# A change to a kernel

A Trainium2 kernel in raw Bass. Each change is traced through the code before it is run; then its result is given, and at the end why.

## The inputs

From the reference program:

~~~python
kernel_name = 'mk_perceiver_d1_seqx_r2_a6c956'
~~~

The reference program's inputs, by name, type and shape:

~~~text
x: float32 [8, 64, 512]
ctx_1024: float32 [8, 1601, 512]
L0_xattn_Wq: float32 [512, 512]
L0_xattn_bq: float32 [512]
L0_xattn_Wk: float32 [512, 512]
L0_xattn_bk: float32 [512]
L0_xattn_Wv: float32 [512, 512]
L0_xattn_bv: float32 [512]
L0_xattn_ln_gamma: float32 [512]
L0_xattn_ln_beta: float32 [512]
L0_attn_q_weight: float32 [512, 16, 32]
L0_attn_v_weight: float32 [512, 16, 32]
L0_attn_out_w: float32 [512, 512]
L0_attn_out_b: float32 [512]
L0_ffn_w_q: float32 [512, 512]
L0_ffn_w_k: float32 [512, 512]
L0_ffn_w_gate: float32 [512, 64]
L0_ffn_value_experts: float32 [8, 8, 512, 64]
L0_ffn_output_experts: float32 [8, 8, 64, 512]
~~~

## The kernel

This version passes the check below. Parts that the changes do not touch are left out, as marked.

~~~python
from contextlib import ExitStack
from math import sqrt
import concourse.bass as bass
from concourse import mybir
F32 = mybir.dt.float32
F32R = mybir.dt.float32r
BF16 = mybir.dt.bfloat16
ALU = mybir.AluOpType
ACT = mybir.ActivationFunctionType
AX_X = mybir.AxisListType.X
P = 128
MASKED = -1e30
LN_EPS = 1e-5
def perceiver_block(nc, a, out):
    B, S, D = a["x"].shape
    T = a["ctx_1024"].shape[1]
    N = B * S
# ... lines 18 to 24 left out
    D1 = D // H1
    H2 = 8
    D2 = D // H2
    NE = 8
    NG = S // 16
    INV1 = 1.0 / sqrt(D1)
# ... lines 31 to 33 left out
    assert (N, D, KC, NT, CH, NG) == (512, 512, 4, 4, 3, 4) and 0 < REM < P
    with ExitStack() as ctx:
        def sb(name, shape, dt=F32):
            return ctx.enter_context(nc.sbuf_tensor(name, shape, dt))
        def sem(name):
            return ctx.enter_context(nc.semaphore(name))
# ... lines 40 to 42 left out
        xres = sb("xres", [P, NT, D])
        xn = sb("xn", [P, NT, D])
        qT = sb("qT", [P, KC, N])
        g32 = sb("g32", [P, KC, D])
        mb = sb("mb", [P, KC, D])
        wk = sb("wk", [P, KC, D])
        kv = sb("kv", [P, B, D])
        sx = sb("sx", [P, B, D])
        wvh = sb("wvh", [P, KC, D], F32R)
        wvl = sb("wvl", [P, KC, D], F32R)
        gh = sb("gh", [P, KC, D], F32R)
        gl = sb("gl", [P, KC, D], F32R)
        par = sb("par", [P, 3, D])
        psum_tmp = sb("psum_tmp", [P, D])
        bq = sb("bq", [P, KC])
        ident = sb("ident", [P, P])
        identb = sb("identb", [P, P], BF16)
        headmask = sb("headmask", [P, P])
        samepos = sb("samepos", [P, 8])
        apart = sb("apart", [P, 8])
        rowrec = sb("rowrec", [P, KC, 4 * NG])
        causal = sb("causal", [P, 4 * P], BF16)
        neghalf = sb("neghalf", [P, S])
        cb = sb("cb", [P, KC, P])
        scol = sb("scol", [P, KC, 4 * B])
        halves = sb("halves", [P, 48])
        hm4 = sb("hm4", [P, 4])
        which = sb("which", [P, 32])
        batch_of = sb("batch_of", [P, B])
        ones = sb("ones", [P, 1])
        blank = sb("blank", [P, D], BF16)
        expo = sb("expo", [P, NT])
        stats = sb("stats", [P, NT, 6])
        mv = sb("mv", [P, NT, 2])
# ... lines 77 to 91 left out
        wg_raw = raw[:, 8, :].rearrange("p (k n) -> p k n", n=P)
        wg_hi = hi[:, 8, :].rearrange("p (k n) -> p k n", n=P)
        wg_lo = lo[:, 8, :].rearrange("p (k n) -> p k n", n=P)
        sxf = sx[:, :, :].rearrange("p b d -> p (b d)")
        vv = sxf[:, 0:NG * H1 * (D1 + 1)].rearrange("p (g h d) -> p g h d", g=NG, h=H1)
# ... lines 97 to 100 left out
        o_buf = [mb, qT]
        gm_rows = nc.dram_tensor("gm_rows", [H2 * NE, N], F32).ap()
        ering = sxf[:, 2112:2112 + 2 * D].rearrange("p (r n) -> p r n", r=2)
        gateT = sxf[:, 3136:3136 + N]
        gsc = raw[:, 11, :].rearrange("p (r n) -> p r n", r=2)
        gates = gsc[:, 0, :]
        gsel = gsc[:, 1, :]
        gm = sxf[:, 3648:3648 + NT * H2 * NE]
        tie = sb("tie", [P, NT * H2 * NE])
        gmax = sb("gmax", [P, NT * H2])
        ps = ctx.enter_context(nc.psum_tensor("ps", [P, 8, 512], F32))
        acc, mir = ps[:, 0:3, :], ps[:, 3:6, :]
        bank = [ps[:, n, :] for n in range(8)]
        ld_x, ld_qv, ld_wq, ld_wv, ld_wk, ld_par, ld_beta = (sem(s) for s in ("ld_x", "ld_qv", "ld_wq", "ld_wv", "ld_wk", "ld_par", "ld_beta"))
        ld_ctx = [sem(f"ld_ctx{c}") for c in range(CH + 1)]
        ld_first, ld_second = sem("ld_first"), sem("ld_second")
        first_hi, first_lo = sem("first_hi"), sem("first_lo")
        ld_bk, ld_bv, ld_wv2, ld_wg = (sem(s) for s in ("ld_bk", "ld_bv", "ld_wv2", "ld_wg"))
        ld_w = [sem("ld_w0"), sem("ld_w1")]
        consts, bfconst, blank_set = sem("consts"), sem("bfconst"), sem("blank_set")
        c_mm, c_done, ld_bq = sem("c_mm"), sem("c_done"), sem("ld_bq")
        s_stats, s_aggr, s_var, s_rstd, s_norm = (
            [sem(f"{s}{n}") for n in range(4)] for s in ("s_stats", "s_aggr", "s_var", "s_rstd", "s_norm"))
        xT_mm, xT_hi, xT_lo = sem("xT_mm"), sem("xT_hi"), sem("xT_lo")
        w_hi, w_lo, wq_low = sem("w_hi"), sem("w_lo"), sem("wq_low")
        q_mm, q_done = sem("q_mm"), sem("q_done")
        ctx_hi, ctx_lo, ctx_sum, sum_out = (sem(s) for s in ("ctx_hi", "ctx_lo", "ctx_sum", "sum_out"))
        gram_mm, cr_act, cr_dve, g_up, mir_mm, g_add, gt_mm, gh_done, gl_done = (
            sem(s) for s in ("gram_mm", "cr_act", "cr_dve", "g_up", "mir_mm", "g_add", "gt_mm", "gh_done", "gl_done"))
        m_mm, m_done, kv_mm, kv_done = (sem(s) for s in ("m_mm", "m_done", "kv_mm", "kv_done"))
        half_ones, s_mm, srow_done, sT_mm, s_done, r_mm, pick_done = (
            sem(s) for s in ("half_ones", "s_mm", "srow_done", "sT_mm", "s_done", "r_mm", "pick_done"))
        bk_near, rk_near, rv_sum, right_near, rb_done, r2_mm, r2_dve, r2_act = (
            sem(s) for s in ("bk_near", "rk_near", "rv_sum", "right_near", "rb_done", "r2_mm", "r2_dve", "r2_act"))
        att_mm, y_done, xb_done, z_done, x1_done, ob_done = (
            sem(s) for s in ("att_mm", "y_done", "xb_done", "z_done", "x1_done", "ob_done"))
        qq_done, vv_mm, vv_done, samepos_done = (sem(s) for s in ("qq_done", "vv_mm", "vv_done", "samepos_done"))
        d_mm, d_add, d_exp, sqb_mm, row_done, d_rec, nv_mm, nv_done, vv_ones = (
            sem(s) for s in ("d_mm", "d_add", "d_exp", "sqb_mm", "row_done", "d_rec", "nv_mm", "nv_done", "vv_ones"))
        lg_mm, mx_done, nm_done, e_done, eT_mm, eT_done = (
            sem(s) for s in ("lg_mm", "mx_done", "nm_done", "e_done", "eT_mm", "eT_done"))
        pT_mm, pT_hi, pT_lo, op_mm, x2_done = (sem(s) for s in ("pT_mm", "pT_hi", "pT_lo", "op_mm", "x2_done"))
        k_done, wg_hi_done, wg_lo_done, gl_mm, gT_done, gl2_mm, ge_done, g_step, gm_done = (
            sem(s) for s in ("k_done", "wg_hi_done", "wg_lo_done", "gl_mm", "gT_done", "gl2_mm", "ge_done", "g_step", "gm_done"))
        gmT_mm, gmT_done, gm_stored = (sem(s) for s in ("gmT_mm", "gmT_done", "gm_stored"))
        ld_rep = [sem("ld_rep0"), sem("ld_rep1")]
        v_zero, v_mm, v_gated, v_added = (sem(s) for s in ("v_zero", "v_mm", "v_gated", "v_added"))
        e_rec, e_scaled, num_mm, oT_done = (sem(s) for s in ("e_rec", "e_scaled", "num_mm", "oT_done"))
        o_mul, o_hi, o_lo, out_mm, fin, st_out = (sem(s) for s in ("o_mul", "o_hi", "o_lo", "out_mm", "fin", "st_out"))
        block = ctx.enter_context(nc.Block())
        W_Q1, W_OUT, W_Q2, W_K2, W_VE, W_OE = 0, 1, 2, 3, 4, 4 + NE
# ... lines 152 to 154 left out
        def half(h):
            return slice(4 * h, 4 * h + 4)
        def parts(e):
            return NT * (e + 1) if e < 2 else 2 * NT + e - 1
        def of_tile(i):
            return slice(i * P, (i + 1) * P)
        def by_batch(t):
            return t.rearrange("p k (b q) -> p k b q", q=S)
        def vq_bank():
            return bank[7][:, 2 * P:3 * P]
        def num_tile(i):
            pair_of_banks = ps[:, 2 * (i // 2):2 * (i // 2) + 2, 2 * P * (i % 2):2 * P * (i % 2) + 2 * P]
            return pair_of_banks.rearrange("p b (k q) -> p k b q", q=S)
        def chunk(c):
            return (slice(ROWS * c, ROWS * c + ROWS), P) if c < CH else (slice(CH * ROWS, CH * ROWS + 1), REM)
# ... lines 170 to 189 left out
        def head_block(t, c, j):
            return t[D1 * j:D1 * j + D1, D1 * c:D1 * c + D1]
        def by_head_of(t):
            return t.rearrange("p (c j d) -> p c j d", j=4, d=D1)
        def spread_heads(t):
            return t[:, 0:P].rearrange("p (c d) -> p c d", d=D1).unsqueeze(2).broadcast_to([P, KC, 4, D1])
        near_heads = headmask[:, :].rearrange("p (j d) -> p j d", d=D1).unsqueeze(1).broadcast_to([P, KC, 4, D1])
# ... lines 197 to 201 left out
        def by_tile(t):
            return t.rearrange("p (c j d) -> p c j d", j=4, d=D1)
        def near4(rows):
            return hm4[rows, :].unsqueeze(1).unsqueeze(3).broadcast_to([rows.stop - rows.start, KC, 4, D1])
        def pair(n):
            return slice(2 * P * n, 2 * P * n + 2 * P)
        def near_heads_of(c):
            return kv[:, 2 * c:2 * c + 2, :].rearrange("p k n -> p (k n)")
        def near_bank(j):
            return (1, 2, 4, 5)[j]
        def num_bank(c, g):
            return ((0, 3), (6, 7), (4, 5), (1, 2))[c][g // 2]
        def num_heads(c):
            pairs = ps[:, 0:4:3, :] if c == 0 else ps[:, num_bank(c, 0):num_bank(c, 0) + 2, :]
            return pairs[:, :, 0:8 * (D1 + 1)].rearrange("p k (h d) -> p k h d", d=D1 + 1)
        def turn_bank(c):
            return bank[3 * (c % 2)]
# ... lines 219 to 229 left out
        def _(sp):
# ... lines 231 to 244 left out
            sp.dma_start(mb[:, :, :], blocks(a["WqT"])).then_inc(ld_wq, 16)
# ... lines 246 to 255 left out
            sp.dma_start(beta, a["beta"].rearrange("(o d) -> o d", o=1).broadcast_to([P, D])).then_inc(ld_beta, 16)
# ... lines 257 to 262 left out
            sp.dma_start(left[0:64, :], a["bk"].rearrange("(o d) -> o d", o=1).broadcast_to([64, D])).then_inc(ld_bk, 16)
            sp.dma_start(right, a["bv"].rearrange("(o d) -> o d", o=1).broadcast_to([P, D])).then_inc(ld_bv, 16)
# ... lines 265 to 267 left out
            for t, name in ((gamma, "gamma"), (out_b, "out_b")):
                sp.dma_start(t, a[name].rearrange("(o d) -> o d", o=1).broadcast_to([P, D])).then_inc(ld_par, 16)
# ... lines 270 to 273 left out
            sp.wait_ge(wg_hi_done, 1)
            sp.dma_start(wg_raw[:, :, 0:H2 * NE], blocks(a["wg"])).then_inc(ld_wg, 16)
# ... lines 276 to 283 left out
            def load_gates(e):
                rows = gm_rows.rearrange("(k hh e) n -> hh e k n", hh=2, e=NE)
                for hh in range(2):
                    sp.dma_start(gate_rep[e % 2][hh * D2:(hh + 1) * D2, :, :],
                                 rows[hh, e].unsqueeze(0).broadcast_to([D2, KC, N])).then_inc(ld_rep[e % 2], 16)
# ... lines 289 to 309 left out
        def _(pool):
            pool.memset(ident[:, :], 0.0).then_inc(consts, 1)
            pool.memset(identb[:, :], 0.0).then_inc(consts, 1)
            pool.memset(headmask[:, :], 1.0).then_inc(consts, 1)
            pool.memset(causal[:, :], 0.0).then_inc(consts, 1)
            pool.memset(ones[:, :], 1.0).then_inc(consts, 1)
# ... lines 316 to 318 left out
            pool.memset(expo[:, :], -0.5).then_inc(consts, 1)
            pool.memset(neghalf[:, :], -0.5).then_inc(consts, 1)
            tie4 = tie[:, :].rearrange("p (g e) -> p g e", e=NE)
            for e in range(NE):
                pool.memset(tie4[:, :, e], float(NE - e)).then_inc(consts, 1)
            pool.wait_ge(consts, 7 + NE)
            for m in (ident, identb):
                pool.affine_select(out=m[:, :], in_=m[:, :], compare_op=ALU.not_equal, fill=1.0, base=0,
                                   pattern=[[-1, P]], channel_multiplier=1).then_inc(consts, 1)
            hm = headmask[:, :].rearrange("p (h d) -> p h d", d=D1)
            pool.affine_select(out=hm, in_=hm, compare_op=ALU.is_ge, fill=0.0, base=0,
                               pattern=[[-D1, 4], [0, D1]], channel_multiplier=1).then_inc(consts, 1)
            pool.wait_ge(consts, 10 + NE)
            pool.affine_select(out=hm, in_=hm, compare_op=ALU.is_ge, fill=0.0, base=D1 - 1,
                               pattern=[[D1, 4], [0, D1]], channel_multiplier=-1).then_inc(consts, 1)
# ... lines 334 to 351 left out
                        pool.wait_ge(ctx_lo, b * 4 + c + 1)
                    pool.tensor_tensor(psum_tmp[0:k, :], (raw[:, 0, :] if t == 1 else psum_tmp[0:k, :]), raw[0:k, t, :],
                                       ALU.add).then_inc(ctx_sum, 1)
                    n += 1
            def masks():
                cz = causal[:, :].rearrange("p (r j) -> p r j", j=S)
                for n, (fill, base, step) in enumerate(((MASKED, -S, -1), (0.0, -S, 0), (MASKED, 0, -1))):
                    if n:
                        pool.wait_ge(bfconst, n)
                    pool.affine_select(out=cz, in_=cz, compare_op=ALU.is_ge, fill=fill, base=base,
                                       pattern=[[0, 2 * KC], [step, S]], channel_multiplier=1).then_inc(bfconst, 1)
            for i in range(NT):
                rstd_of(0, i)
            sums(0, True)
            with pool.Fori(1, B) as b:
                sums(b, False)
            masks()
            pool.wait_ge(s_norm[0], NT)
            pool.wait_ge(ld_beta, 16)
            pool.wait_ge(sum_out, B)
            for i in range(NT):
                pool.tensor_tensor(xres[:, i, :], xres[:, i, :], beta[:, :], ALU.add).then_inc(xb_done, 1)
            for i in range(3):
                rstd_of(1, i)
                rstd_of(2, i)
            def add_out_b(i):
                if i == 0:
                    pool.wait_ge(ld_par, 32)
                pool.wait_ge(s_norm[2], i + 1)
                pool.tensor_tensor(xres[:, i, :], xres[:, i, :], out_b[:, :], ALU.add).then_inc(ob_done, 1)
            for i in range(3):
                add_out_b(i)
            rstd_of(1, 3)
            rstd_of(2, 3)
            add_out_b(3)
            pool.wait_ge(kv_mm, B)
            pool.memset(wg_raw[:, :, H2 * NE:P], 0.0).then_inc(wg_hi_done, 1)
            for i in range(NT):
                rstd_of(3, i)
            pool.wait_ge(nv_mm, KC)
# ... lines 392 to 402 left out
        def _(act):
# ... lines 404 to 445 left out
            def m_copy(b, ms=range(KC)):
                for m in ms:
                    act.wait_ge(m_mm, b * 4 + m + 1)
                    act.activation(mb[:, m, :], bank[6 + m % 2][:, :], ACT.Copy).then_inc(m_done, 1)
# ... lines 450 to 454 left out
            act.activation(wvh[:, :, :], mb[:, :, :], ACT.Copy).then_inc(w_hi, 1)
# ... lines 456 to 488 left out
            def w_high(n, slot, count):
                act.wait_ge(ld_w[slot], 16 * count)
# ... lines 491 to 510 left out
            def group_spread(n):
                act.wait_ge(r2_mm, n + 1)
                src = group_bank(n).rearrange("p (m d) -> p m d", d=D1)
                dst = kv[:, groups[n][0]:groups[n][1], :].rearrange("p b (c j d) -> p (b c) j d", j=4, d=D1)
                for j in range(4):
                    act.activation(dst[:, :, j, :], src, ACT.Copy, scale=headmask[:, D1 * j:D1 * j + 1]).then_inc(r2_act, 1)
# ... lines 517 to 541 left out
            def nearness(c):
                act.wait_ge(d_add, 2 * c + 2)
                act.activation(near_heads_of(c), near_heads_of(c), ACT.Exp, scale=2.0 * INV1).then_inc(d_exp, 1)
            def values_out(g):
                act.wait_ge(vv_mm, g + 1)
                act.activation(vv[:, g, :, 0:D1], vv_bank(g)[:, :].rearrange("p (h d) -> p h d", d=D1), ACT.Copy,
                               scale=INV1).then_inc(vv_done, 1)
            def near_high(c):
                act.wait_ge(pT_mm, c + 1)
                act.activation(natural(wvh[:, c, :]), grouped(turn_bank(c)[:, :]), ACT.Copy).then_inc(pT_hi, 1)
# ... lines 552 to 555 left out
            w_high(W_Q2, 0, 2)
# ... lines 557 to 561 left out
            act.wait_ge(wg_hi_done, 1)
            act.activation(wg_hi, wg_raw, ACT.Copy).then_inc(wg_hi_done, 1)
# ... lines 564 to 567 left out
            def exps(u):
# ... lines 569 to 571 left out
                for s in range(H2):
                    act.activation(ering[:, u % 2, s * S:(s + 1) * S], bank[u % 2][:, s * S:(s + 1) * S], ACT.Exp,
# ... lines 574 to 615 left out
        def _(pe):
            def value_query_products():
                pe.wait_ge(ld_qv, 16)
                pe.wait_ge(ld_w[0], 16)
                for c in range(KC):
                    for k in range(KC):
                        for j in range(4):
                            cols = slice(c * P + D1 * j, c * P + D1 * j + D1)
                            mm = pe.matmul(head_block(vq_bank(), c, j), raw[:, k, cols], g32[:, k, cols], start=(k == 0), stop=(k == KC - 1),
                                           skip_group_check=True)
# ... lines 626 to 635 left out
            def first_transposes(part):
                if part == 0:
                    pe.wait_ge(consts, 11 + NE)
# ... lines 639 to 728 left out
            def g_transposes(b):
                pe.wait_ge(g_add, b * 5 + 5)
                for n, (row, col) in enumerate(((3, 0), (0, 1), (0, 2), (1, 2), (1, 3), (2, 3))):
                    mm = pe.transpose(mir[:, n // 4, (n % 4) * P:(n % 4 + 1) * P], g32[:, row, col * P:(col + 1) * P], ident[:, :])
                mm.then_inc(gt_mm, 1)
            def m_part(b, m, first):
# ... lines 735 to 744 left out
                for k in range(KC):
                    rows = slice(m * P, (m + 1) * P)
# ... lines 747 to 749 left out
            def kv_part(b, cs=range(KC)):
                if cs.start == 0:
                    pe.wait_ge(m_done, b * 4 + 4)
                for c in cs:
                    for k in range(KC):
                        for j in range(4):
                            cols = slice(c * P + D1 * j, c * P + D1 * j + D1)
                            mm = pe.matmul(head_block(bank[6], c, j), wk[:, k, cols], mb[:, k, cols],
# ... lines 758 to 760 left out
            def last_kv_part():
                b = B - 1
                for k in range(KC):
# ... lines 764 to 766 left out
                    for c in range(KC):
                        for j in range(4):
                            cols = slice(c * P + D1 * j, c * P + D1 * j + D1)
                            pe.matmul(head_block(bank[6], c, j), wk[:, k, cols], mb[:, k, cols],
                                      start=(k == 0 and c == 0), stop=False, skip_group_check=True)
                for c in range(KC):
                    for j in range(4):
                        cols = slice(c * P + D1 * j, c * P + D1 * j + D1)
                        mm = pe.matmul(head_block(bank[6], c, j), left[:, cols], right_of(b)[:, cols],
                                       start=False, stop=True, skip_group_check=True)
# ... lines 777 to 784 left out
            def run_in():
                pe.wait_ge(blank_set, 1)
# ... lines 787 to 812 left out
            def turn_sums():
                pe.wait_ge(srow_done, 1)
                for k in range(KC):
                    mm = pe.transpose(bank[7][:, k * P:(k + 1) * P], srow[:, k * P:(k + 1) * P], ident[:, :])
# ... lines 817 to 827 left out
            def group_corrections(n):
# ... lines 829 to 835 left out
                pe.matmul(group_bank(n), ident[:, :], kv[:, first:end, 0:P], start=True, stop=False, skip_group_check=True)
                pe.wait_ge(rb_done, end)
                at = group_bank(n).rearrange("p (b m) -> p b m", m=P)
                for c in range(KC):
                    for j in range(4):
                        cols = slice(c * P + D1 * j, c * P + D1 * j + D1)
                        mm = pe.matmul(at[D1 * j:D1 * j + D1, :, D1 * c:D1 * c + D1], left[:, cols], raw[:, 4 + first:4 + end, cols],
                                       start=False, stop=True, skip_group_check=True)
                mm.then_inc(r2_mm, 1)
            def attend(i):
# ... lines 846 to 857 left out
                for c in range(KC):
                    for b in (2 * i, 2 * i + 1):
                        cols = slice(c * P, (c + 1) * P)
                        p0 = S * (b % 2)
                        mm = pe.matmul(att_bank(i)[p0:p0 + S, cols], qT[:, c, b * S:(b + 1) * S], kv[:, b, cols],
# ... lines 863 to 883 left out
            def transposes_1(i):
                pe.wait_ge(s_norm[2], i + 1)
                for k in range(KC):
                    mm = pe.transpose(bank[xT_bank(1, k)][:, i * P:(i + 1) * P], xn[:, i, k * P:(k + 1) * P], ident[:, :])
                    if i % 2:
                        mm.then_inc(xT_mm, 1)
            def half_norms(c):
                pe.wait_ge(qq_done, c + 1)
                for g in range(NG):
                    col = c % 2 * NG * 4 + g
                    mm = pe.matmul(norm_bank(c)[:, col:col + 3 * NG + 1:NG], xn[:, c, g * P:(g + 1) * P],
                                   headmask[:, :].rearrange("p (h d) -> p h d", d=D1)[:, :, 0], start=True, stop=True)
                if c % 2:
                    mm.then_inc(sqb_mm, 1)
            def project_1(n, cs):
                for c in cs:
                    if n == 0:
                        pe.wait_ge(y_done, (3, 2, 0, 4)[c])
                    for k in range(KC):
                        if c == 0:
                            pe.wait_ge(xT_lo, KC + KC * n + k + 1)
                        cols = slice(c * P, (c + 1) * P)
# ... lines 906 to 926 left out
            def distances(p):
# ... lines 928 to 930 left out
                for cg in range(2):
                    for j in range(4):
                        row = slice(D1 * j, D1 * j + D1)
                        other = xn[row, 2 * p:2 * p + 2, :].rearrange("p c (g s n) -> p (c g) s n", s=2, n=S)[:, :, cg, :]
                        pe.matmul(ps[S * cg:S * cg + S, near_bank(j), :], neghalf[row, :], other, start=True, stop=False,
                                  skip_group_check=True)
                pe.wait_ge(q_done, KC + 2 * p + 2)
                for c in range(2):
                    for g in range(NG):
                        for cg in range(2):
                            tok = slice(g * P + S * cg, g * P + S * cg + S)
                            for j in range(4):
                                row = slice(D1 * j, D1 * j + D1)
                                dst = ps[S * cg:S * cg + S, near_bank(j), c * 2 * P + g * S:c * 2 * P + g * S + S]
                                mm = pe.matmul(dst, qT[row, 2 * p + c, tok], qT[row, 2 * p + c, tok], start=False, stop=True,
                                               skip_group_check=True)
                mm.then_inc(d_mm, 1)
            def head_values(g):
                if g < 2:
                    pe.wait_ge(qq_done, g + 3)
                if g == 2:
                    pe.wait_ge(row_done, 1)
                if g == 3:
                    pe.wait_ge(vv_done, 2)
                for c in range(KC):
# ... lines 956 to 984 stand in the diff
            project_1(1, range(3, KC))
            half_norms(2)
            head_values(0)
            half_norms(3)
            head_values(1)
# ... lines 990 to 1004 stand in the diff
                    pe.wait_ge(gmT_done, 1)
                else:
                    pe.wait_ge(eT_done, u - 1)
                for s in range(KC):
                    mm = pe.transpose(bank[2 + u % 2][:, s * P:(s + 1) * P], ering[:, u % 2, s * P:(s + 1) * P], ident[:, :])
                mm.then_inc(eT_mm, 1)
            def out_part(i, ks):
                for k in ks:
                    pe.wait_ge(pT_lo, k + 1)
                    rows = slice(i * P, (i + 1) * P)
                    mm = three(pe, out_bank(i)[:, :], wvh[:, k, rows], wvl[:, k, rows], hi[:, 4 + k, :], lo[:, 4 + k, :],
                               k == 0, k == KC - 1)
                if k == KC - 1:
# ... lines 1018 to 1020 left out
            turn_values(2)
            turn_values(3)
# ... lines 1023 to 1030 left out
            def turn_gates():
                pe.wait_ge(gT_done, 1)
                ne = H2 * NE
                for i in range(NT):
                    mm = pe.transpose(bank[1][:, i * ne:(i + 1) * ne], gateT[0:ne, i * P:(i + 1) * P], ident[0:ne, 0:ne])
                mm.then_inc(gl2_mm, 1)
            def queries(c, h):
                if h == 0:
                    pe.wait_ge(x2_done, c + 1)
                for k in range(KC):
                    if c == 0:
                        pe.wait_ge(xT_lo, pair_base(2, h) + k + 1)
                    cols = slice(c * P, (c + 1) * P)
# ... lines 1044 to 1047 left out
            def keys(c):
                for k in range(KC):
                    cols = slice(c * P, (c + 1) * P)
# ... lines 1051 to 1060 left out
            pe.wait_ge(wg_lo_done, 1)
            for k in range(KC):
                mm = three(pe, bank[0][:, :], wg_hi[:, k, :], wg_lo[:, k, :], gh[:, k, :], gl[:, k, :], k == 0, k == KC - 1)
# ... lines 1064 to 1071 left out
            def logits_2(i):
                if i == 0:
# ... lines 1074 to 1076 left out
                    pe.wait_ge(bfconst, 3)
                if i == 2:
                    pe.wait_ge(e_done, 2 * H2)
                pe.matmul(bank[i % 2][:, :], identb[:, :], causal[:, :], start=True, stop=False, skip_group_check=True)
            def logits_of_heads(i):
                for n in range(4):
                    if i == 0 and n == KC - 1:
                        pe.wait_ge(k_done, KC)
                    for b in range(2):
                        tok = slice(i * P + b * S, i * P + b * S + S)
                        for hh in range(2):
                            j = slice(D2 * hh, D2 * hh + D2)
                            mm = pe.matmul(bank[i % 2][j, n * P + b * S:n * P + b * S + S], qT[j, n, tok], mb[j, n, tok],
                                           start=False, stop=(n == 3 and b == 1), skip_group_check=True)
                mm.then_inc(lg_mm, 1)
            def turn_gm():
                pe.wait_ge(gm_done, 1)
                ne = H2 * NE
                for i in range(NT):
                    mm = pe.transpose(bank[2][0:ne, i * P:(i + 1) * P], gm[:, i * ne:(i + 1) * ne], ident[:, :])
                mm.then_inc(gmT_mm, 1)
            def value_block(e, i):
                if e:
                    pe.wait_ge(v_gated, e * NT + i - 3)
                for k in range(KC):
                    rows = slice(i * P, (i + 1) * P)
# ... lines 1103 to 1105 left out
            def weigh(i):
# ... lines 1107 to 1109 left out
                for n in range(4):
                    for b in range(2):
                        row = slice(b * S, b * S + S)
                        col = 2 * P * (i % 2) + n * S
                        for hh in range(2):
                            mm = pe.matmul(bank[2 * (i // 2) + b][hh * D2:(hh + 1) * D2, col:col + S], vals[row, i, 2 * n + hh, :],
                                           kv[row, i, n * P + hh * S:n * P + hh * S + S], start=True, stop=True, skip_group_check=True)
# ... lines 1117 to 1134 left out
            def output_products(e):
                pe.wait_ge(w_lo, e + (7 + NE))
                bh, bl = ((wvh, wvl), (gh, gl))[e % 2]
                for i in range(NT):
# ... lines 1139 to 1147 left out
                    for k in range(KC):
                        rows = slice(i * P, (i + 1) * P)
# ... lines 1150 to 1158 left out
        def _(dve):
# ... lines 1160 to 1166 left out
            def norm_back(n, i):
                src = xn if n == 1 else xres
                dve.wait_ge(s_rstd[n], i + 1)
                dve.tensor_scalar(xn[:, i, :], src[:, i, :], mv[:, i, 0:1], rstd[:, i:i + 1],
                                  ALU.subtract, ALU.mult).then_inc(s_norm[n], 1)
            def xT_low(n, ks=range(KC)):
                for k in ks:
                    dve.wait_ge(xT_hi, KC * (n + n // 2) + k + 1)
                    dve.tensor_tensor(gl[:, k, :], bank[xT_bank(n, k)][:, :], gh[:, k, :].bitcast(F32), ALU.subtract).then_inc(xT_lo, 1)
            def query_copy(k):
                dve.wait_ge(q_mm, k + 1)
                dve.tensor_scalar(qT[:, k, :], bank[6 + k % 2][:, :], bq[:, k:k + 1], INV1, ALU.add, ALU.mult).then_inc(q_done, 1)
            def ctx_low(b, c):
                r, k = chunk(c)
                dve.wait_ge(ctx_hi, b * 4 + c + 1)
                dve.tensor_tensor(lo[0:k, r, :], raw[0:k, r, :], hi[0:k, r, :].bitcast(F32), ALU.subtract).then_inc(ctx_lo, 1)
# ... lines 1183 to 1203 left out
            def gl_lower(b):
                dve.wait_ge(gh_done, b * 3 + 1)
                dve.tensor_tensor(lower(glf), mir[:, 0:2, :].rearrange("p m n -> p (m n)")[:, 0:6 * P].rearrange("p (m n) -> p m n", m=3),
                                  lower(ghf).bitcast(F32), ALU.subtract).then_inc(gl_done, 1)
            def gl_upper(b):
                dve.wait_ge(g_add, b * 5 + 5)
                dve.wait_ge(gh_done, b * 3 + 3)
                dve.tensor_tensor(upper(glf, 5 * P), upper(g32f, 5 * P), upper(ghf, 5 * P).bitcast(F32), ALU.subtract).then_inc(gl_done, 1)
                dve.tensor_tensor(last_block(glf), last_block(g32f), last_block(ghf).bitcast(F32), ALU.subtract).then_inc(gl_done, 1)
# ... lines 1213 to 1215 left out
            def kv_spread(b):
                dve.wait_ge(kv_mm, b + 1)
                dve.tensor_tensor(by_head_of(kv[:, b, :]), spread_heads(bank[6]), near_heads, ALU.mult).then_inc(kv_done, 1)
            def sum_copy(b):
                dve.wait_ge(ctx_sum, b * NADD + NADD)
                dve.tensor_scalar(sx[:, b, :], psum_tmp[:, :], 1.0, None, ALU.mult).then_inc(sum_out, 1)
            def first_low(c, t):
# ... lines 1223 to 1227 left out
                dve.tensor_tensor(lo[:, r, :], raw[:, r, :], hi[:, r, :].bitcast(F32), ALU.subtract
                                  ).then_inc(first_lo if t < ROWS - 1 else ctx_lo, 1)
            dve.memset(blank[:, :], 0.0).then_inc(blank_set, 1)
# ... lines 1231 to 1244 left out
            def wq_part(ks, done):
                dve.tensor_tensor(wvl[:, ks, :], mb[:, ks, :], wvh[:, ks, :].bitcast(F32), ALU.subtract).then_inc(done, 1)
            dve.wait_ge(w_hi, 1)
            wq_part(slice(0, 3), wq_low)
            xT_low(0, (2, 3))
            wq_part(slice(3, 4), w_lo)
# ... lines 1251 to 1261 left out
            dve.tensor_tensor(wvl[:, :, :], wv_raw, wvh[:, :, :].bitcast(F32), ALU.subtract).then_inc(w_lo, 1)
# ... lines 1263 to 1265 left out
            dve.tensor_tensor(gl[:, :, :], g32[:, :, :], gh[:, :, :].bitcast(F32), ALU.subtract).then_inc(gl_done, 3)
            dve.tensor_reduce(samepos[:, :], ident[:, :].rearrange("p (m q) -> p q m", q=8), AX_X, ALU.add).then_inc(samepos_done, 1)
            dve.wait_ge(samepos_done, 1)
            dve.tensor_scalar(apart[:, :], samepos[:, :], 1.0, -MASKED, ALU.subtract, ALU.mult).then_inc(samepos_done, 1)
            dve.tensor_reduce(hm4[:, :], ident[:, :].rearrange("p (n j) -> p j n", j=4), AX_X, ALU.add).then_inc(pick_done, 1)
            dve.tensor_reduce(which[:, :], ident[:, :].rearrange("p (n j) -> p n j", j=4), AX_X, ALU.add).then_inc(pick_done, 1)
# ... lines 1272 to 1294 left out
            def w_low(n, slot):
                dve.wait_ge(w_hi, n + 3)
                dve.tensor_tensor(lo[:, half(slot), :], raw[:, half(slot), :], hi[:, half(slot), :].bitcast(F32),
                                  ALU.subtract).then_inc(w_lo, 1)
# ... lines 1299 to 1302 left out
            top, low = slice(0, 64), slice(64, P)
            dve.tensor_tensor(by_tile(left[top, :]), by_tile(left[top, :]), near4(top), ALU.mult).then_inc(bk_near, 1)
            dve.wait_ge(r_mm, 1)
            dve.wait_ge(ld_bv, 16)
            dve.scalar_tensor_tensor(out=right[top, :], in0=right[top, :], scalar=0.5 * T, in1=bank[0][top, :],
                                     op0=ALU.mult, op1=ALU.add).then_inc(rv_sum, 1)
            dve.tensor_tensor(by_tile(left[low, :]), by_tile(bank[0][low, :]), near4(low), ALU.mult).then_inc(rk_near, 1)
            dve.wait_ge(rv_sum, 1)
            dve.wait_ge(pick_done, 3)
            dve.tensor_tensor(by_tile(right), by_tile(right), near4(slice(0, P)), ALU.mult).then_inc(right_near, 1)
            w_low(W_Q1, 0)
            def group_spread(n):
                dve.wait_ge(r2_mm, n + 1)
                for b in range(groups[n][0], groups[n][1]):
                    m = b - groups[n][0]
                    dve.tensor_tensor(by_head_of(kv[:, b, :]), spread_heads(group_bank(n)[:, m * P:(m + 1) * P]), near_heads,
                                      ALU.mult).then_inc(r2_dve, 1)
            def last_gl_low():
                dve.wait_ge(gh_done, B * 3 - 1)
                dve.tensor_tensor(upper(glf, 5 * P), upper(g32f, 5 * P), upper(ghf, 5 * P).bitcast(F32), ALU.subtract).then_inc(gl_done, 1)
                dve.tensor_tensor(last_block(glf), last_block(g32f), last_block(ghf).bitcast(F32), ALU.subtract).then_inc(gl_done, 1)
                dve.wait_ge(gh_done, B * 3)
                dve.tensor_tensor(lower(glf), mir[:, 0:2, :].rearrange("p m n -> p (m n)")[:, 0:6 * P].rearrange("p (m n) -> p m n", m=3),
                                  lower(ghf).bitcast(F32), ALU.subtract).then_inc(gl_done, 1)
            def part1_out(i):
# ... lines 1328 to 1335 left out
                dve.scalar_tensor_tensor(out=z[:, i, :], in0=xn[:, i, :], scalar=mv[:, i, 0:1], in1=gamma[:, :],
                                         op0=ALU.subtract, op1=ALU.mult).then_inc(z_done, 1)
            def part1_residual(i):
# ... lines 1339 to 1341 left out
                dve.scalar_tensor_tensor(out=xres[:, i, :], in0=z[:, i, :], scalar=rstd[:, i:i + 1], in1=xres[:, i, :],
                                         op0=ALU.mult, op1=ALU.add).then_inc(x1_done, 1)
                dve.wait_ge(x1_done, i + 1)
                norm_front(2, i)
            def xT_pair_low(n, h, ks):
                for k in ks:
                    dve.wait_ge(xT_hi, pair_base(n, h) + k + 1)
                    dve.tensor_tensor(gl[:, k, pair(h)], bank[xT_bank(n, k)][:, pair(h)], gh[:, k, pair(h)].bitcast(F32),
                                      ALU.subtract).then_inc(xT_lo, 1)
# ... lines 1351 to 1369 left out
            dve.wait_ge(consts, 11 + NE)
            dve.tensor_tensor(by_head_of(cb[:, :, :].rearrange("p k n -> p (k n)")), spread_heads(vq_bank()), near_heads,
                              ALU.mult).then_inc(c_done, 1)
            dve.memset(vv[:, :, :, D1:D1 + 1], 1.0).then_inc(vv_ones, 1)
            w_low(W_OUT, 1)
            def row_part(m):
                dve.wait_ge(sqb_mm, m + 1)
                if m == 0:
                    dve.wait_ge(kv_mm, B)
                    dve.wait_ge(samepos_done, 2)
                dve.scalar_tensor_tensor(out=row_terms[:, 2 * m:2 * m + 2, :, :, :].rearrange("p c j g q -> p (c j g) q"),
                                         in0=norm_bank(2 * m)[:, 0:2 * NG * 4].unsqueeze(2).broadcast_to([P, 2 * NG * 4, 8]), scalar=-0.5,
                                         in1=apart[:, :].unsqueeze(1).broadcast_to([P, 2 * NG * 4, 8]),
                                         op0=ALU.mult, op1=ALU.add).then_inc(row_done, 1)
            def near_add(c):
                dve.wait_ge(d_mm, c // 2 + 1)
                dve.wait_ge(row_done, c // 2 + 1)
                for m in range(2):
                    row = row_terms[:, c, 2 * m:2 * m + 2, :, :].rearrange("p j g q -> p (j g) q").unsqueeze(2).broadcast_to([P, 2 * NG, 8, 8])
                    dve.tensor_tensor(near_heads_of(c)[:, 4 * P * m:4 * P * m + 4 * P].rearrange("p (h s q) -> p h s q", s=8, q=8),
                                      ps[:, near_bank(2 * m):near_bank(2 * m) + 2, pair(c % 2)].rearrange("p j (g s q) -> p j g s q", s=8, q=8),
                                      row, ALU.add).then_inc(d_add, 1)
            def near_norm(c):
                dve.wait_ge(nv_mm, c + 1)
                dve.reciprocal(rowrec[:, c, :].rearrange("p (k h) -> p k h", k=2), num_heads(c)[:, :, :, D1]).then_inc(d_rec, 1)
                dve.wait_ge(d_rec, c + 1)
                per_head = rowrec[:, c, :].rearrange("p (k h) -> p k h", k=2).unsqueeze(3).broadcast_to([P, 2, 8, D1])
                dve.tensor_tensor(mb[:, c, :].rearrange("p (k h d) -> p k h d", k=2, d=D1), num_heads(c)[:, :, :, 0:D1], per_head,
                                  ALU.mult).then_inc(nv_done, 1)
            def near_low(c):
                dve.wait_ge(pT_hi, c + 1)
                dve.tensor_tensor(natural(wvl[:, c, :]), grouped(turn_bank(c)[:, :]), natural(wvh[:, c, :].bitcast(F32)),
                                  ALU.subtract).then_inc(pT_lo, 1)
            row_part(0)
            near_add(0)
            near_add(1)
# ... lines 1406 to 1422 stand in the diff
                    dve.wait_ge(e_done, H2 * (u - 1))
                segments = bank[u % 2][:, :].rearrange("p (s n) -> p s n", n=S)
                dve.tensor_reduce(rz[:, u % 2, :], segments, AX_X, ALU.max).then_inc(mx_done, 1)
                dve.wait_ge(mx_done, u + 1)
                dve.tensor_scalar(negmax[:, u % 2, :], rz[:, u % 2, :], -1.0, None, ALU.mult).then_inc(nm_done, 1)
            def unit_scale(u):
                dve.wait_ge(e_done, H2 * (u + 1))
                dve.reciprocal(erec[:, u % 2, :], esum[:, u % 2, :]).then_inc(e_rec, 1)
                dve.wait_ge(e_rec, u + 1)
                e = ering[:, u % 2, :].rearrange("p (s n) -> p s n", n=S)
                dve.tensor_tensor(e, e, erec[:, u % 2, :].unsqueeze(2).broadcast_to([P, H2, S]), ALU.mult).then_inc(e_scaled, 1)
            def unit_eT(u, dst):
                dve.wait_ge(eT_mm, u + 1)
                dve.tensor_copy(dst, bank[2 + u % 2][:, :]).then_inc(eT_done, 1)
# ... lines 1437 to 1455 left out
            w_low(W_K2, 1)
            step = [0]
            def link(ins):
                step[0] += 1
                ins.then_inc(g_step, 1)
# ... lines 1461 to 1463 left out
            def gate_part(n):
                if n == 0:
                    dve.wait_ge(ge_done, 1)
                    link(dve.tensor_scalar(gates, gates, 1.0, None, ALU.add))
                    link(dve.reciprocal(gates, gates))
                if n == 1:
                    link(dve.tensor_reduce(gmax[:, :], by_head(gates), AX_X, ALU.max))
                    link(dve.tensor_tensor(by_head(gsel), by_head(gates), gmax[:, :].unsqueeze(2).broadcast_to([P, NT * H2, NE]), ALU.is_equal))
                if n == 2:
                    link(dve.tensor_tensor(gsel, gsel, tie[:, :], ALU.mult))
                    link(dve.tensor_reduce(gmax[:, :], by_head(gsel), AX_X, ALU.max))
                if n == 3:
                    link(dve.tensor_tensor(by_head(gsel), by_head(gsel), gmax[:, :].unsqueeze(2).broadcast_to([P, NT * H2, NE]), ALU.is_equal))
                    dve.tensor_tensor(gm, gsel, gates, ALU.mult).then_inc(gm_done, 1)
            w_low(W_VE, 0)
            for k in range(KC):
                dve.wait_ge(q_mm, 3 * KC + k + 1)
                dve.tensor_copy(mb[:, k, :], bank[2 + k][:, :]).then_inc(k_done, 1)
                gate_part(k)
            def gated(e, i):
# ... lines 1484 to 1487 left out
                dve.tensor_tensor(tmp[:, i % 2, :].rearrange("p (h k) -> p h k", k=D2),
                                  bank[4 + i][:, :].rearrange("p (h k) -> p h k", k=D2),
                                  g.broadcast_to([P, H2, D2]), ALU.mult).then_inc(v_gated, 1)
            def expert_lo(w):
                dve.wait_ge(w_hi, w + 7)
                dve.tensor_tensor(lo[:, half(w % 2), :], raw[:, half(w % 2), :], hi[:, half(w % 2), :].bitcast(F32),
                                  ALU.subtract).then_inc(w_lo, 1)
# ... lines 1495 to 1505 left out
            def o_times(e, i):
                if e == 0:
                    dve.wait_ge(num_mm, 2 * (i // 2) + 2)
                    dve.wait_ge(ld_rep[0], 32)
                    dve.tensor_tensor(by_batch(mb[:, :, of_tile(i)]), num_tile(i), by_batch(gate_rep[0][:, :, of_tile(i)]),
                                      ALU.mult).then_inc(o_mul, 1)
                else:
                    dve.wait_ge(oT_done, i + 1)
                    dve.wait_ge(ld_rep[1], 32)
                    dve.tensor_tensor(qT[:, :, of_tile(i)], oT[:, :, of_tile(i)], gate_rep[1][:, :, of_tile(i)], ALU.mult).then_inc(o_mul, 1)
            def o_low(e, i):
                dve.wait_ge(o_hi, NT * e + i + 1)
                dve.tensor_tensor((wvl, gl)[e][:, :, of_tile(i)], o_buf[e][:, :, of_tile(i)], (wvh, gh)[e][:, :, of_tile(i)].bitcast(F32),
                                  ALU.subtract).then_inc(o_lo, 1)
# ... lines 1520 to 1543 left out
            for e in range(2, NE):
                dve.wait_ge(ld_rep[e % 2], 32 * (e // 2 + 1))
                dve.wait_ge(o_hi, parts(e - 2))
                dve.tensor_tensor(o_buf[e % 2][:, :, :], oT[:, :, :], gate_rep[e % 2][:, :, :], ALU.mult).then_inc(o_mul, 1)
                expert_lo(NE + e)
                dve.wait_ge(o_hi, parts(e))
                dve.tensor_tensor((wvl, gl)[e % 2][:, :, :], o_buf[e % 2][:, :, :], (wvh, gh)[e % 2][:, :, :].bitcast(F32),
                                  ALU.subtract).then_inc(o_lo, 1)
# ... lines 1552 to 1554 left out
def kernel(x, ctx_1024, L0_xattn_Wq, L0_xattn_bq, L0_xattn_Wk, L0_xattn_bk, L0_xattn_Wv, L0_xattn_bv,
# ... lines 1556 to 1560 left out
    D = x.shape[-1]
# ... lines 1562 to 1583 left out
~~~

## The check

Each version is built for the chip and then run in the instruction-level simulator with its race detector on. The run must end, and the outputs must be finite and agree with the reference within bounds. A version can fail by a data race, a semaphore race, a deadlock, NaN or inf, wrong values, a read of memory that it has not written, or a refusal by the build. The simulator fills memory that was never written with NaN and refuses most reads of bytes that still belong to an earlier tile. The race detector takes semaphore waits and drains, with what follows from them, as order. Queue order serves between TensorE's matmuls and transposes, except in the row-tile case below; on another engine it does not order a compute instruction's write after an earlier compute instruction's read, whatever the distance. It also counts as data races, when nothing orders them, two engines on one PSUM bank and 32-partition quadrant, reads included; two matmuls from different row tiles of one tiling mode into one bank and quadrant; and two Pool instructions in which different Q7 cores both read or both write the same 16 partitions, the cores being counted from each operand's start partition. A wait on an engine's compute instruction covers its earlier compute instructions. Most reads of SBUF or PSUM bytes last written under another tensor's name are refused, padding included.

## Change 1, to the kernel above

~~~diff
--- before.py
+++ after.py
@@ -956,29 +956,38 @@
                     pe.wait_ge(q_done, KC + c + 1)
                     mm = pe.matmul(vv_bank(g)[:, c * P:(c + 1) * P], qT[:, c, g * P:(g + 1) * P], cb[:, c, :], start=True, stop=True)
                 mm.then_inc(vv_mm, 1)
-            def near_values(c, gs=range(NG)):
-                pe.wait_ge(d_exp, c + 1)
-                if c == 0:
+            def near_values(n, gs):
+                pe.wait_ge(d_exp, 2 * n + 2)
+                if n == 0:
                     pe.wait_ge(vv_ones, 1)
                     pe.wait_ge(row_done, 2)
-                if c == 2:
+                else:
                     pe.wait_ge(d_add, 8)
                 for g in gs:
-                    pe.wait_ge(vv_done, g + 1 if c != 1 or g < 2 else NG)
+                    pe.wait_ge(vv_done, g + 1 if g < 2 else NG)
                     for j in range(4):
-                        for cg in range(2):
-                            row = slice(S * cg, S * cg + S)
-                            col = (g % 2) * 4 + j
-                            mm = pe.matmul(bank[num_bank(c, g)][row, col * (D1 + 1):(col + 1) * (D1 + 1)],
-                                           near_heads_of(c)[row, j * 2 * P + g * S:j * 2 * P + g * S + S],
-                                           vv[row, g, 4 * c + j, :], start=True, stop=True, skip_group_check=True)
+                        for turned in range(2):
+                            c = 2 * n + turned
+                            for cg in range(2):
+                                row = slice(S * cg, S * cg + S)
+                                out_row = S * (1 - cg if turned else cg)
+                                col = (g % 2) * 4 + j
+                                mm = pe.matmul(bank[num_bank(c, g)][out_row:out_row + S, col * (D1 + 1):(col + 1) * (D1 + 1)],
+                                               near_heads_of(c)[row, j * 2 * P + g * S:j * 2 * P + g * S + S],
+                                               vv[row, g, 4 * c + j, :], start=True, stop=True, skip_group_check=True)
                 if gs.stop == NG:
-                    mm.then_inc(nv_mm, 1)
+                    mm.then_inc(nv_mm, 2)
             def turn_values(c):
                 pe.wait_ge(nv_done, c + 1)
                 for g in range(NG):
                     tok = slice(g * P, (g + 1) * P)
-                    mm = pe.transpose(turn_bank(c)[:, tok], mb[:, c, tok], ident[:, :])
+                    if c % 2 == 0:
+                        mm = pe.transpose(turn_bank(c)[:, tok], mb[:, c, tok], ident[:, :])
+                    else:
+                        for side in range(2):
+                            row = slice(S * side, S * side + S)
+                            back = g * P + S * (1 - side)
+                            mm = pe.transpose(turn_bank(c)[:, back:back + S], mb[row, c, tok], ident[row, row])
                 mm.then_inc(pT_mm, 1)
             distances(0)
             pe.wait_ge(c_done, 1)
@@ -990,15 +999,12 @@
             distances(1)
             head_values(2)
             near_values(0, range(0, 2))
+            head_values(3)
+            near_values(0, range(2, NG))
             near_values(1, range(0, 2))
-            head_values(3)
-            near_values(2, range(0, 2))
-            near_values(0, range(2, NG))
+            turn_values(0)
             near_values(1, range(2, NG))
-            near_values(2, range(2, NG))
-            turn_values(0)
             turn_values(1)
-            near_values(3)
             def transpose_e(u):
                 pe.wait_ge(e_scaled, u + 1)
                 if u < 2:
@@ -1406,17 +1412,17 @@
             row_part(1)
             near_add(2)
             near_add(3)
-            w_low(W_Q2, 0)
             near_norm(0)
             near_norm(1)
+            near_low(0)
             near_norm(2)
-            near_low(0)
             near_low(1)
-            dve.wait_ge(wg_hi_done, 2)
-            dve.tensor_tensor(wg_lo, wg_raw, wg_hi.bitcast(F32), ALU.subtract).then_inc(wg_lo_done, 1)
             near_norm(3)
             near_low(2)
             near_low(3)
+            w_low(W_Q2, 0)
+            dve.wait_ge(wg_hi_done, 2)
+            dve.tensor_tensor(wg_lo, wg_raw, wg_hi.bitcast(F32), ALU.subtract).then_inc(wg_lo_done, 1)
             def unit_max(u):
                 dve.wait_ge(lg_mm, u + 1)
                 if u >= 2:
~~~

### Trace

1. The diff in order.
 - `near_values(n, gs)`: takes a pair of heads-blocks c = 2n, 2n+1; the odd one writes swapped output halves via `out_row`; waits `d_exp` 2n+2, `vv_ones`, `row_done`, `d_add`, `vv_done`; `nv_mm` rises by 2. Banks from `num_bank`.
 - `turn_values(c)`: for odd c, eight half transposes replace four, from `mb[row, c, tok]` with `ident[row, row]` into `turn_bank(c)`.
 - PE call order: `head_values(3)` moves, the pairs are issued, and `turn_values(0)` comes before the last `near_values`.
 - DVE order: `w_low(W_Q2, 0)` and the `wg_lo` subtraction move to the end; `near_low(0)` comes before `near_norm(2)`.

2. `near_values` addresses. For n=0, g=0, j=0: c=0 writes `bank[0]`, with cg=0 reading rows 0-63 into 0-63 and cg=1 reading rows 64-127 into 64-127. For c=1, `out_row = S * (1 - cg ...)` sends rows 0-63 to 64-127 and rows 64-127 to 0-63 of bank 6. For g=3, banks are 3 and 7. For n=1 the banks are 4 or 5 (c=2) and 1 or 2 (c=3). Do two row tiles meet in one bank and quadrant? Within any bank only one c writes, and for that c each output half always has one source row tile. Bank 6 quadrants 0-1 see only row tile 64; quadrants 2-3 only row tile 0. This part is disjoint.

3. Earlier content of those banks. Banks 1, 2, 4, 5 hold the distances; `pe.wait_ge(d_add, 8)` covers all eight `near_add` instructions for n=1, so those PE writes were complete and read. For banks 0 and 3, `pe.wait_ge(row_done, 2)` remains, now also ahead of c=1. `head_values(3)` formerly followed writes to bank 0 and bank 6 and preceded bank 4; it still does. The lines that define `vv_bank` are left out, but its relation to those banks is unchanged.

4. Counts. `near_norm(c)` waits `nv_mm` c+1: the first pair raises it to 2, which serves c=0 and 1; the second raises it to 4. The `then_inc(nv_mm, 2)` is on the last matmul of the last g, c odd, cg=1. Does it also cover c even? The Trainium skill's TensorE page states that matmuls start and complete in program order, so yes. `d_exp` 2 and 4 are the sums of `nearness(0..1)` and `nearness(0..3)`.

5. Deadlock question. DVE now runs `near_norm(0)`, `near_norm(1)`, `near_low(0)`, `near_norm(2)`. `near_low(0)` needs `pT_hi` 1, hence `pT_mm` 1 from `turn_values(0)`. That needs `nv_done` 1, and on the PE it follows `near_values(1, range(0, 2))`, which needs `d_exp` 4 and `d_add` 8, from `near_add(3)` earlier on DVE. Then `near_values(1, range(2, NG))` supplies `nv_mm` 4 without needing `near_low`. `turn_values(1)` needs `nv_done` 2, already reached. `near_low(1)` follows from it. No cycle appears in the printed lines; the surrounding ACT calls are partly left out.

6. Reuse of turn banks. `turn_bank(c)` is `bank[3 * (c % 2)]`: banks 0, 3, 0, 3. `turn_values(0)` overwrites bank 0 after `nv_done` 1, the end of `near_norm(0)`, which read banks 0 and 3. `turn_values(2)` waits `nv_done` 3; `near_low(0)` now stands before `near_norm(2)` on DVE, and it itself waited on `pT_hi` 1, so both readers of bank 0 are done. `turn_values(3)` waits `nv_done` 4, after `near_low(1)`. This closes.

7. Values of the odd transposes. For c=1, `mb[0:64, 1, tok]` holds the results of source rows 64-127. With side=0, `back = g * P + S`, so they land at columns 64-127, the right tokens. With side=1, rows 64-127 land at columns 0-63. `ident[row, row]` is a 64×64 identity on the same partitions as the data. The layout is undone correctly, and the per-partition reciprocals in `near_norm` are consistent with the swap.

8. Row tiles in the odd transposes. For c=1, g=0, the two instructions are:
 - side 0: input partitions 0-63, K=64, output `turn_bank(1)[:, 64:128]`, all 128 partitions of bank 3;
 - side 1: input partitions 64-127, K=64, output `turn_bank(1)[:, 0:64]`, all 128 partitions of bank 3.
 Does the different column range keep them apart? The Trainium skill's PSUM page gives the unit as bank × 32-partition quadrant, not address, and says different row tiles must not access one bank at the same time, with software responsible for keeping them apart. A transpose is a TensorE matmul, and both have the same shape, so they are row tiles 0 and 64 of one tiling mode. Both write quadrants 0 to 3 of bank 3.

9. Is there any order between them? The body of `for side in range(2)` contains no wait; the only wait in `turn_values` is `nv_done` at the head, and the only increment, `pT_mm`, comes after all eight. Queue order does not serve across row tiles under the check. The pattern repeats: side 1 of g=0 against side 0 of g=1, up to g=3, and again for c=3 in bank 3. By contrast `distances` gives each row tile its own `near_bank(j)`, and `weigh` adds `b` to its bank index. Nothing here separates these writes, on any schedule.

10. The moved DVE work. `w_low(W_Q2, 0)` waits `w_hi` and reads `raw`, `hi` slot 0 as before; `w_lo` keeps the same sequence of calls relative to `w_low(W_OUT, 1)` and `w_low(W_K2, 1)`. The `wg_lo` subtraction still waits `wg_hi_done` 2. Later arrival delays the consumers only.

11. Weighing. The pairing in `near_values`, the counts, the token mapping and the reuse of banks 0 and 3 hold up. The half transposes of odd c put row tiles 0 and 64 into the same bank and quadrants with nothing between them, certain on every schedule and met at `turn_values(1)`. The forecast is a data race reported there, before any comparison of outputs.

Verdict before the run: it fails with a data race (chance of passing: 5 in 100).

### Result

The version failed with a data race.

~~~text
PsumBankConflict: PSUM bank conflict (core 0): PE WRITE(ps) and the earlier PE WRITE(ps) both use PSUM bank 3, partitions 0-31, and nothing orders them: the earlier instruction is PE instruction #2741 and engine PE is only synchronized with PE instructions through #2672. PSUM collision: two Tensor Engine matmuls from different row tiles (stationary operands at SBUF partitions 0 and 64, tiling mode 64x128) write the same PSUM bank quadrant (partitions 0-127 and 0-127) without ordering. The PE array runs different row tiles of one tiling mode concurrently; on trn2 this is NRT error 1004 (PSUM_COLLISION) at 4 or more fp32 columns per matmul and silently wrong sums at 1-2 columns.
Prior Instruction I-2842 :  PE Matmult wait:S[nv_done]>=2 out=[dt.float32@ps_set+1600:[[4096, 128], [1, 64]]] in=[dt.float32@ident_set:[[128, 64], [1, 64]], dt.float32@mb_set+512:[[2048, 64], [1, 128]]] start_tensor_calc=True stop_tensor_calc=True is_transpose=True tile_size=(64, 128) tile_position=(0, 0) 
Current Instruction I-2843 :  PE Matmult out=[dt.float32@ps_set+1536:[[4096, 128], [1, 64]]] in=[dt.float32@ident_set+8256:[[128, 64], [1, 64]], dt.float32@mb_set+131584:[[2048, 64], [1, 128]]] start_tensor_calc=True stop_tensor_calc=True is_transpose=True tile_size=(64, 128) tile_position=(64, 0) 
~~~

## Trying a fix

Step 8, with step 9, found this fault: I-2842 and I-2843 are sides 0 and 1 of `turn_values(1)` at g=0. Their stationary operands are `mb` from partitions 0 and 64, and their outputs are `ps_set+1600` and `+1536`, columns 64 and 0 of bank 3. Keeping the swap needs all 128 rows in each product.

~~~diff
--- before.py
+++ after.py
@@ -988,5 +988,5 @@
                             row = slice(S * side, S * side + S)
                             back = g * P + S * (1 - side)
-                            mm = pe.transpose(turn_bank(c)[:, back:back + S], mb[row, c, tok], ident[row, row])
+                            mm = pe.matmul(turn_bank(c)[:, back:back + S], mb[:, c, tok], ident[:, row], start=True, stop=True)
                 mm.then_inc(pT_mm, 1)
             distances(0)
~~~

Each product now has K=128, so no separate row tiles remain and queue order serves in bank 3. `ident[:, row]` selects the same 64 source rows, the other rows add zeros, and `back` still undoes the swap. The increment count is unchanged. The risks are an ordinary fp32 matmul replacing a transpose, whose selection should be exact to well within the bounds, and a fault in the reordered calls that the first message hid; the printed waits support that order. Chance of passing: 85 in 100.

The patched version passed the check.

The patched version passed, which confirms the cure under the check; it was not run on a chip. The patch cures the fault without an added wait and keeps the paired `near_values` and both new orders. It gives up the split into row tiles 0 and 64: eight full-height matmuls replace the half transposes. "Keeping the swap needs all 128 rows in each product" is too strong, since a semaphore wait between the sides would also order them.

## Why change 1 failed

The rule that decides the case stands in the stated check and on the Trainium skill's PSUM page: two row tiles of one tiling mode need synchronization on one bank and quadrant, and disjoint columns do not replace it. Before the change each transpose in `turn_values` took `mb[:, c, tok]` whole, so there was one row tile and queue order served.

The hazard is the chip's too: by that page such writes raise error 1004 at 4 or more fp32 columns, and these have 64.

The trace in hindsight. The forecast before the run was right. Step 8 decided it by taking the unit as bank and quadrant rather than column range, and step 9 by finding no wait between the sides. One phrase in step 3 is inexact and changes nothing: `pe.wait_ge(row_done, 2)` is not "now also" ahead of c=1, because before the change the PE already issued `near_values(0, range(0, 2))`, with that wait, ahead of `near_values(1, range(0, 2))`. The failing run never compared the values of step 7. The patched version did, with the same `back` and the same selected rows, and its outputs agreed within the bounds. It leaves the paired `near_values`, the PE order and the DVE order as they were. Step 3 on `vv_bank` and step 5 on ACT rested partly on left-out lines.

To carry over. When one transpose or matmul is split by input partitions into partial-height ones, compare the row tiles with the bank and quadrants they write: disjoint columns of one bank and quadrant do not separate two row tiles that nothing orders.
